# A change to a kernel

A Trainium2 kernel in raw Bass for eight cores. Each change is traced through the code before it is run; then its result is given, and at the end why.

## The inputs

From the reference program:

~~~python
kernel_name = 'mk_seq_preln_d1_jaxref_4096_3ba95e'
def setup_inputs(seed: int = 0):
    np.random.seed(seed)
    _w = jnp.asarray
    def _L0_attn_setup():
        import jax, jax.numpy as jnp
        import numpy as np
        B, S, H = (1, 2048, 4096)
        NH = 32
        Q_LORA, KV_LORA = (1536, 512)
        QK_NOPE, QK_ROPE = (128, 64)
        Q_HEAD = QK_NOPE + QK_ROPE
        V_HEAD = 128
        key = jax.random.key(seed)
        ks = jax.random.split(key, 12)
        def lin(k, out_d, in_d):
            s = 1.0 / np.sqrt(in_d)
            return jax.random.uniform(k, (out_d, in_d), jnp.float32, -s, s)
        return {'hidden_size': jax.random.normal(ks[0], (B, S, H), jnp.float32), 'Wq_c': lin(ks[1], Q_LORA, H), 'bq_c': jnp.zeros((Q_LORA,), jnp.float32), 'Wq_up': lin(ks[2], NH * Q_HEAD, Q_LORA), 'bq_up': jnp.zeros((NH * Q_HEAD,), jnp.float32), 'Wkv_c': lin(ks[3], KV_LORA + QK_ROPE, H), 'bkv_c': jnp.zeros((KV_LORA + QK_ROPE,), jnp.float32), 'Wkv_up': lin(ks[4], NH * (QK_NOPE + V_HEAD), KV_LORA), 'bkv_up': jnp.zeros((NH * (QK_NOPE + V_HEAD),), jnp.float32), 'Wo': lin(ks[5], H, V_HEAD), 'bo': jnp.zeros((H,), jnp.float32)}
    _L0_attn_in = _L0_attn_setup()
    def _L0_ffn_setup():
        import jax, jax.numpy as jnp
        import numpy as np
        B_, S, D_IN, D_OUT = (4, 2048, 4096, 4096)
        N, RANK, ALPHA = (8, 16, 32)
        SCALE = ALPHA / RANK
        key = jax.random.key(seed)
        kx, ka, kb, kw, kbias = jax.random.split(key, 5)
        x = jax.random.normal(kx, (B_, S, D_IN), dtype=jnp.float32)
        lora_A = jax.random.normal(ka, (N, RANK, D_IN), dtype=jnp.float32) * (1.0 / np.sqrt(D_IN))
        lora_B = jax.random.normal(kb, (N, D_OUT, RANK), dtype=jnp.float32) * (1.0 / np.sqrt(RANK))
        W = jax.random.normal(kw, (D_OUT, D_IN), dtype=jnp.float32) * (1.0 / np.sqrt(D_IN))
        bias = jax.random.normal(kbias, (D_OUT,), dtype=jnp.float32) * 0.01
        lora_weights = jnp.full((N,), 1.0 / N, dtype=jnp.float32)
        return {'x': x, 'lora_A': lora_A, 'lora_B': lora_B, 'W': W, 'bias': bias, 'lora_weights': lora_weights}
    _L0_ffn_in = _L0_ffn_setup()
    _d = {
        "L0_attn_hidden_size": _L0_attn_in["hidden_size"],
        "L0_attn_Wq_c": _L0_attn_in["Wq_c"],
        "L0_attn_bq_c": _L0_attn_in["bq_c"],
        "L0_attn_Wq_up": _L0_attn_in["Wq_up"],
        "L0_attn_bq_up": _L0_attn_in["bq_up"],
        "L0_attn_Wkv_c": _L0_attn_in["Wkv_c"],
        "L0_attn_bkv_c": _L0_attn_in["bkv_c"],
        "L0_attn_Wkv_up": _L0_attn_in["Wkv_up"],
        "L0_attn_bkv_up": _L0_attn_in["bkv_up"],
        "L0_attn_Wo": _L0_attn_in["Wo"],
        "L0_attn_bo": _L0_attn_in["bo"],
        "L0_ffn_lora_A": _L0_ffn_in["lora_A"],
        "L0_ffn_lora_B": _L0_ffn_in["lora_B"],
        "L0_ffn_W": _L0_ffn_in["W"],
        "L0_ffn_bias": _L0_ffn_in["bias"],
        "L0_ffn_lora_weights": _L0_ffn_in["lora_weights"],
    }
    _x0 = _d["L0_attn_hidden_size"]
    _d["L0_attn_hidden_size"] = jax.random.normal(jax.random.fold_in(jax.random.key(seed), 1), (1, 8192, 4096), dtype=_x0.dtype)
    del _x0
    return _d
~~~

## The kernel

This version passes the check below. Parts that the changes do not touch are left out, as marked.

~~~python
import math
import numpy as np
import concourse.bass as bass
import concourse.mybir as mybir
from concourse.bass_utils import run_bass_kernel_spmd
from contextlib import ExitStack
F32 = mybir.dt.float32
BF16 = mybir.dt.bfloat16
AF = mybir.ActivationFunctionType
ALU = mybir.AluOpType
AX = mybir.AxisListType
NCORE = 8
S = 8192
D = 4096
TOK = 1024
NPAIR = 16
NH = 32
NST = 32
QL = 1536
QH = 192
NOPE = 128
VH = 128
ISQ = 1.0 / math.sqrt(QH)
EPS = 1e-5
NTB = 16
FORDER = (4, 0, 1, 2, 3)
ST_SUM1 = 2
ST_SUM0 = 18
ST_NEGC = 24
ST_Q = (3, 5, 7, 11, 13, 15)
def build_nc():
    nc = bass.Bass("TRN2", target_bir_lowering=False)
    d_xT = nc.dram_tensor("xT_til", [NTB, 128, 32 * 512], F32, kind="ExternalInput")
    d_wqc = nc.dram_tensor("wqc_til", [4, 128, 32 * 384], F32, kind="ExternalInput")
    d_bqc = nc.dram_tensor("bqc_t", [128, 12], F32, kind="ExternalInput")
    d_wqup = nc.dram_tensor("wqup_til", [128, NPAIR, 12 * 384], F32, kind="ExternalInput")
    d_bqup = nc.dram_tensor("bqup_t", [128, 48], F32, kind="ExternalInput")
    d_wkvc = nc.dram_tensor("wkvc_til", [128, 32 * 576], F32, kind="ExternalInput")
    d_bkvc = nc.dram_tensor("bkvc_t", [128, 5], F32, kind="ExternalInput")
    d_wkK = nc.dram_tensor("wkK_til", [128, NH, 4 * 128], F32, kind="ExternalInput")
    d_bkK = nc.dram_tensor("bkupK_t", [128, 32], F32, kind="ExternalInput")
    d_wkV = nc.dram_tensor("wkV_til", [128, NH, 4 * 128], F32, kind="ExternalInput")
    d_bkV = nc.dram_tensor("bkvV_cols", [128, 32], F32, kind="ExternalInput")
    d_woT = nc.dram_tensor("woT", [VH, D], F32, kind="ExternalInput")
    d_bo = nc.dram_tensor("bo_t", [128, 32], F32, kind="ExternalInput")
    d_wfT = nc.dram_tensor("wffn_til", [32, 128, 32 * 128], F32, kind="ExternalInput")
    d_fb = nc.dram_tensor("ffnb_t", [128, 32], F32, kind="ExternalInput")
    d_laT = nc.dram_tensor("loraA_til", [128, 32 * 128], F32, kind="ExternalInput")
    d_lbT = nc.dram_tensor("loraBT", [128, D], F32, kind="ExternalInput")
    d_lw = nc.dram_tensor("lwrep", [128, 1], F32, kind="ExternalInput")
    d_ones = nc.dram_tensor("ones_row", [1, 128], F32, kind="ExternalInput")
    d_qcF = nc.dram_tensor("qcF_dram", [2, 128, 12 * 512], BF16)
    d_out = nc.dram_tensor("outT_c", [D, TOK], F32, kind="ExternalOutput")
    with ExitStack() as ctx:
        E = ctx.enter_context
        def sb(name, shape, dt=F32):
            return E(nc.sbuf_tensor(name, shape, dt))
        def sem(name):
            return E(nc.semaphore(name))
        sb_ones = sb("sb_ones", [1, 128])
        sb_bqc = sb("sb_bqc", [128, 12])
        sb_bqup = sb("sb_bqup", [128, 48])
        sb_bkvc = sb("sb_bkvc", [128, 5])
        sb_bkK = sb("sb_bkK", [128, 32])
        sb_bkV = sb("sb_bkV", [128, 32])
        sb_lw = sb("sb_lw", [128, 1])
        sb_coef = sb("sb_coef", [128, 1])
        sb_bvsum = sb("sb_bvsum", [128, 1])
        sb_invd = sb("sb_invd", [128, 128])
        sb_neg1 = sb("sb_neg1", [128, 1], BF16)
        sb_nws = sb("sb_nws", [128, 5])
        sb_nwq = sb("sb_nwq", [128, 12])
        sb_invd_bf = sb("sb_invd_bf", [128, 128], BF16)
        sb_neg1f = sb("sb_neg1f", [128, 1])
        sb_bo = sb("sb_bo", [128, 32])
        sb_fb = sb("sb_fb", [128, 32])
        sb_bres = sb("sb_bres", [128, 32])
        sb_nwf = sb("sb_nwf", [128, 33])
        sb_onef = sb("sb_onef", [128, 128])
        sb_kmx = sb("sb_kmx", [128, 17])
        sb_qmx = sb("sb_qmx", [128, 6])
        sb_qmax = sb("sb_qmax", [128, 1])
        sb_kmax = sb("sb_kmax", [128, 1])
        sb_qm = sb("sb_qm", [1, 1])
        sb_km = sb("sb_km", [1, 1])
        sb_cqk = sb("sb_cqk", [1, 1])
        sb_negc_col = sb("sb_negc_col", [128, 2])
        AR_N = 51456
        OS_BASE = AR_N - 1536
        arena = sb("arena", [128, AR_N])
        class Carver:
            def __init__(self, base=0, limit=AR_N):
                self.off = base
                self.limit = limit
            def take(self, nfree, dtype):
                ef32 = nfree if dtype == F32 else (nfree + 1) // 2
                ef32 = (ef32 + 15) & ~15
                assert self.off + ef32 <= self.limit
                ap = arena[:, self.off:self.off + ef32]
                self.off += ef32
                if dtype == BF16:
                    ap = ap.bitcast(BF16)[:, 0:nfree]
                return ap
        ps = E(nc.psum_tensor("ps", [128, 4096], F32))
        def bank(b):
            return ps[:, b * 512:(b + 1) * 512]
        B = Carver()
        b_kvn = [B.take(S, BF16) for _ in range(4)]
        b_rope = B.take(S // 2, BF16)
        AB = B.off
        A = Carver(AB)
# ... lines 112 to 122 left out
        def a_wq(buf, dc):
            o = 2048 + 3072 * buf + (dc % 8) * 384
            return b_kvn[dc // 8][:, o:o + 384]
        B = Carver(a_x0, a_x0 + 4 * 2048)
# ... lines 127 to 132 left out
        B = Carver(AB, a_x0)
# ... lines 134 to 136 left out
        B = Carver(a_x0 + 4 * 2048, OS_BASE)
# ... lines 138 to 144 left out
        b_osum = arena[:, OS_BASE:OS_BASE + 1024]
        b_osbf = arena[:, OS_BASE + 1024:OS_BASE + 1536].bitcast(BF16)
        C = Carver(0, 16384)
        c_la = C.take(32 * 128, BF16).rearrange("p (c f) -> p c f", c=32)
        c_x2b_hi = [C.take(TOK, BF16) for _ in range(16)]
        c_ring = [C.take(TOK, F32) for _ in range(6)]
        C = Carver(AB, AB + 4096)
        c_wf = [C.take(32 * 128, BF16).rearrange("p (c f) -> p c f", c=32) for _ in range(2)]
        C = Carver(a_x0, a_x0 + 3072 + 2304)
        c_xE = [C.take(TOK, F32) for _ in range(3)]
        c_woT = C.take(D, BF16)
        C = Carver(a_x0 + 8192, a_x0 + 8192 + 4096)
        c_xV = [C.take(TOK, F32) for _ in range(4)]
        C = Carver(a_x0 + 8192, a_x0 + 8192 + 4096)
        c_wf += [C.take(32 * 128, BF16).rearrange("p (c f) -> p c f", c=32) for _ in range(2)]
        C = Carver(16384, AB)
        c_lb = C.take(D, BF16)
        C = Carver(AB + 4096, a_x0)
        c_x2b = [C.take(TOK, BF16) for _ in range(8)]
        c_ws = [C.take(128, F32) for _ in range(2)]
        C = Carver(a_x0 + 3072 + 2304, a_x0 + 8192)
        c_m = C.take(TOK, F32)
        c_rs = C.take(TOK, F32)
        C = Carver(a_x0 + 8192 + 4096, OS_BASE)
        c_x2b += [C.take(TOK, BF16) for _ in range(8)]
        c_x2b += c_x2b_hi
        c_sq = [C.take(TOK, F32) for _ in range(2)]
        c_acc = C.take(TOK, F32)
        c_t1 = [C.take(512, F32) for _ in range(2)]
        c_t2 = [C.take(512, F32) for _ in range(2)]
        c_hT = C.take(TOK, BF16)
        c_outs = c_sq[0][:, 0:512], c_sq[0][:, 512:1024], c_sq[1][:, 0:512], c_sq[1][:, 512:1024]
        def c_xT(i):
            return c_xV[i] if i < 4 else c_xE[i - 4] if i < 7 else c_ring[(i - 7) % 6]
        s_const = sem("s_const")
        s_xc = [sem(f"s_xc{i}") for i in range(8)]
# ... lines 181 to 188 left out
        s_wqup = sem("s_wqup")
        s_la = sem("s_la")
        s_lb = sem("s_lb")
        s_wo = sem("s_wo")
        s_xT = [sem(f"s_xT{i}") for i in range(13)]
        s_wf = [sem(f"s_wf{i}") for i in range(4)]
        s_out = [sem(f"s_out{i}") for i in range(4)]
        a_set = sem("a_set")
        w1_set = sem("w1_set")
        nws_mm = sem("nws_mm")
# ... lines 199 to 217 left out
        up_mm = sem("up_mm")
        nc_mm = sem("nc_mm")
        sc_mm = sem("sc_mm")
        pv_mm = sem("pv_mm")
        sum_mm = sem("sum_mm")
        op_mm = sem("op_mm")
        mean_mm = sem("mean_mm")
        eq2_mm = sem("eq2_mm")
        la_mm = sem("la_mm")
        nw_mm = sem("nw_mm")
        fr_mm = sem("fr_mm")
        ff_mm = sem("ff_mm")
        wf_rd = sem("wf_rd")
        v_coef = sem("v_coef")
        v_bvsum = sem("v_bvsum")
        q_ev = sem("q_ev")
        up_ev = sem("up_ev")
        os_zero = sem("os_zero")
        rope_mx = sem("rope_mx")
        q_gmax = sem("q_gmax")
        q_max = sem("q_max")
        k_tmax = sem("k_tmax")
        k_max = sem("k_max")
        g_q = sem("g_q")
        g_k = sem("g_k")
# ... lines 243 to 251 left out
        o_add = sem("o_add")
        os_b = sem("os_b")
        os_bf = sem("os_bf")
        bres = sem("bres")
        x2_ev = sem("x2_ev")
        sq2_rdy = sem("sq2_rdy")
        sq2_add = sem("sq2_add")
        m2_cp = sem("m2_cp")
        nmm2 = sem("nmm2")
        var2 = sem("var2")
        std2 = sem("std2")
        rs2 = sem("rs2")
        ws_red = sem("ws_red")
        nw_ev = sem("nw_ev")
        ht_a = sem("ht_a")
        ht_ev = sem("ht_ev")
        ff_a = sem("ff_a")
        ff_b = sem("ff_b")
        fr_ev = sem("fr_ev")
        fo = sem("fo")
        def ev_kv(tb, k):
            return (tb * 5 if tb < 2 else 24 + tb * 5) + k + 1
        def ev_q(j):
            return 10 + j + 1
        def xc(tb, c):
            n = tb * 4 + c
            return n % 8, 16 * (n // 8 + 1)
        def wait_phase_a(e):
            e.wait_ge(ev_fin, ev_kv(NTB - 1, 4))
            e.wait_ge(kv_mm, 5 * NTB)
            e.wait_ge(rope_lo, NTB)
            for i in range(2):
                e.wait_ge(s_rdup[i], 16 * NTB // 2)
            for i in range(2):
                e.wait_ge(s_qcst[i], 16 * 12)
        def wait_phase_b(e):
            e.wait_ge(os_bf, 1)
            e.wait_ge(pv_mm, NH * NST)
            e.wait_ge(p_exp, NH * NST * 2)
            e.wait_ge(up_ev, NH * 32)
        def wait_block_14(e):
            e.wait_ge(kv_mm, 5 * 15)
            e.wait_ge(sq_add, 31 * 15)
        def qev(p, g):
            return 8 * p + 4 * (g // 3) + (1, 2, 4)[g % 3]
        def up_bank(u):
            return bank(u % 4) if u < 32 else bank(6)
        order8 = [("q", 0, g) for g in range(6)] + [("negc", 0)]
        for h in range(NH):
            if h > 0:
                order8.append(("sum", 2 * h - 1))
            if h % 2 == 1 and h < NH - 1:
                order8 += [("q", (h + 1) // 2, g) for g in range(6)]
            order8.append(("sum", 2 * h))
# ... lines 306 to 308 left out
        def wait_bank8(e, use):
            i = order8.index(use)
            if i == 0:
                return
            last = order8[i - 1]
            if last[0] == "q":
                e.wait_ge(q_ev, qev(last[1], last[2]))
            elif last[0] == "negc":
                e.wait_ge(negc, last[1] + 1)
            else:
                e.wait_ge(rcp, last[1] + 1)
        def sync_prog(y):
# ... lines 321 to 324 left out
            def dup_rope(tb):
                y.wait_ge(ev_fin, ev_kv(tb, 0))
                y.dma_start(out=b_rope[64:128, tb * 256:tb * 256 + 256], in_=a_rst[tb % 2][0:64, :]).then_inc(s_rdup[tb % 2], 16)
# ... lines 328 to 336 left out
            def load_qch(p, half):
                y.dma_start(out=b_qch, in_=bass.AP(d_qcF, half * (128 * 12 * 512),
                                                   [[12 * 512, 128], [512, 12], [1, 512]])).then_inc(s_qch[half], 16)
            def dup_q_rope(p, half):
                y.wait_ge(q_ev, qev(p, 3 * half + 2))
                cols = slice(half * 512, half * 512 + 512)
                q0, q1 = b_Qr[2 * p % 3], b_Qr[(2 * p + 1) % 3]
                y.dma_start(out=q0[64:128, cols], in_=q0[0:64, cols]).then_inc(s_qdup, 16)
                y.dma_start(out=q1[0:64, cols], in_=q1[64:128, cols]).then_inc(s_qdup, 16)
# ... lines 346 to 358 left out
            def load_xT(i):
                slot = i if i < 7 else 7 + (i - 7) % 6
                y.dma_start(out=c_xT(i).rearrange("p (a b) -> p a b", a=2),
                            in_=bass.AP(d_xT, (i % 32) * 512, [[32 * 512, 128], [128 * 32 * 512, 2], [1, 512]])
                            ).then_inc(s_xT[slot], 16)
# ... lines 364 to 368 left out
            for i in range(13, 64):
                if i - 6 < 32:
                    y.wait_ge(x2_ev, i - 6 + 1)
                else:
                    y.wait_ge(fr_ev, 2 * (i - 6 - 32 + 1))
                load_xT(i)
            for i in range(4):
                y.wait_ge(s_out[i], 16 * 16)
        def gpsimd_prog(g):
            g.dma_start(out=a_w[:, :, 0:576], in_=d_wkvc.ap().rearrange("p (c f) -> p c f", c=32)).then_inc(s_wkvc, 16)
            g.memset(a_w[:, :, 576:577], 1.0).then_inc(w1_set, 1)
            def load_x(n):
                g.dma_start(out=a_x[n % 8].rearrange("p c f -> p (c f)"),
                            in_=bass.AP(d_xT, (n // 4) * (128 * 32 * 512) + (n % 4) * 4096, [[32 * 512, 128], [1, 4096]])
                            ).then_inc(s_xc[n % 8], 16)
            def load_wq(pas):
                for l in range(4):
                    o = 2048 + 3072 * (pas % 2)
                    g.dma_start(out=b_kvn[l][:, o:o + 3072],
                                in_=bass.AP(d_wqc, pas * (128 * 32 * 384) + l * 3072, [[32 * 384, 128], [1, 3072]])
                                ).then_inc(s_wqc[pas % 2], 16)
# ... lines 390 to 405 left out
            def load_wk(h):
                g.dma_start(out=b_wkK[h % 2], in_=bass.AP(d_wkK, h * 512, [[NH * 512, 128], [128, 4], [1, 128]])).then_inc(s_wkK[h % 2], 16)
                g.dma_start(out=b_wkV[h % 2], in_=bass.AP(d_wkV, h * 512, [[NH * 512, 128], [128, 4], [1, 128]])).then_inc(s_wkV[h % 2], 16)
            def load_wqup(p):
                g.dma_start(out=b_wqup, in_=bass.AP(d_wqup, p * (12 * 384), [[NPAIR * 12 * 384, 128], [384, 12], [1, 384]])).then_inc(s_wqup, 16)
# ... lines 411 to 414 left out
            for h in range(NH):
# ... lines 416 to 421 left out
                if h % 2 == 0:
                    g.wait_ge(q_max, h // 2 + 1)
                    g.tensor_reduce(sb_qm[:, :], sb_qmax[:, :], AX.C, ALU.max).then_inc(g_q, 1)
                g.wait_ge(k_max, h + 1)
                g.tensor_reduce(sb_km[:, :], sb_kmax[:, :], AX.C, ALU.max).then_inc(g_k, 1)
                if h % 2 == 0 and h // 2 + 1 < NPAIR:
                    g.wait_ge(q_mm, 6 * (h // 2 + 1))
                    load_wqup(h // 2 + 1)
            def load_wf(o):
                g.dma_start(out=c_wf[o % 4].rearrange("p c f -> p (c f)"),
                            in_=bass.AP(d_wfT, o * (128 * 32 * 128), [[32 * 128, 128], [1, 32 * 128]])).then_inc(s_wf[o % 4], 16)
            g.wait_ge(q_mm, 6 * NPAIR)
            g.wait_ge(up_mm, 32 * NH)
            g.wait_ge(sc_mm, 2 * NST * (NH - 1))
            g.dma_start(out=c_woT, in_=d_woT.ap()).then_inc(s_wo, 16)
            g.dma_start(out=c_la.rearrange("p c f -> p (c f)"), in_=d_laT.ap()).then_inc(s_la, 16)
            load_wf(0)
            load_wf(1)
            g.wait_ge(sc_mm, 2 * NST * NH)
            g.dma_start(out=c_lb, in_=d_lbT.ap()).then_inc(s_lb, 16)
            g.wait_ge(x2_ev, 4)
            load_wf(2)
            load_wf(3)
            for o in range(4, 32):
                g.wait_ge(wf_rd, o - 3)
                g.wait_ge(ws_red, o - 4 + 2)
                load_wf(o)
        def scalar_prog(s):
            def squares(tb, c):
                slot, val = xc(tb, c)
                s.wait_ge(s_xc[slot], val)
                for d in range(8):
                    dc = c * 8 + d
                    if dc >= 2:
                        s.wait_ge(sq_add, tb * 31 + max(dc - 2, 1))
                    elif tb > 0:
                        s.wait_ge(sq_add, (tb - 1) * 31 + 30 + dc)
                    s.activation(a_sq[dc % 2], a_x[slot][:, d, :], AF.Square).then_inc(sq_rdy, 1)
            def copy_row(tb):
                s.wait_ge(kv_mm, tb * 5 + 1)
                if tb >= 2:
                    s.wait_ge(ev1, ev_kv(tb - 2, 4) if tb >= 4 else ev_q(23))
                s.copy(a_m[tb % 2][64:65, :], bank(4)[64:65, :]).then_inc(row_cp, 1)
            def copy_mean(tb):
                s.wait_ge(sb_mm, tb + 1)
                s.copy(a_m[tb % 2], bank(5)).then_inc(m_cp, 1)
            def root_rs(tb):
                s.wait_ge(var_r, tb + 1)
                s.activation(a_rs[tb % 2], a_rs[tb % 2], AF.Sqrt).then_inc(std_r, 1)
            def finish_kv(tb, k):
# ... lines 472 to 475 left out
                if f == 4:
# ... lines 477 to 481 left out
                    s.activation(a_rst[tb % 2][0:64, :].rearrange("p (j k) -> p j k", k=128), t[:, :, 1, :],
                                 AF.Identity, bias=sb_bkvc[0:64, 4:5]).then_inc(ev_fin, 1)
                else:
                    s.activation(b_kvn[f][:, cols], a_t[(n - 1) % 2], AF.Identity,
                                 bias=sb_bkvc[:, f:f + 1]).then_inc(ev_fin, 1)
            def finish_q(j):
                n = ev_q(j)
                fg = (j // 6) * 3 + j % 3
                s.wait_ge(ev2, n)
                if j >= 2:
                    s.wait_ge(s_qcst[j % 2], 16 * (j // 2))
                s.activation(a_qcst[j % 2], a_t[(n - 1) % 2], AF.Identity, bias=sb_bqc[:, fg:fg + 1]).then_inc(ev_fin, 1)
# ... lines 494 to 520 left out
            def evict_up(u):
                h, i = u // 32, u % 32
                s.wait_ge(up_mm, u + 1)
                if i < 16:
                    if i == 0 and h >= 2:
                        s.wait_ge(sc_mm, 2 * NST * (h - 1))
                    s.activation(b_K[h % 2][:, i * 512:i * 512 + 512], up_bank(u), AF.Identity,
                                 bias=sb_bkK[:, h:h + 1]).then_inc(up_ev, 1)
                else:
                    if i == 16 and h >= 2:
                        s.wait_ge(pv_mm, NST * (h - 1))
                    s.copy(b_V[h % 2][:, (i - 16) * 512:(i - 16) * 512 + 512], up_bank(u)).then_inc(up_ev, 1)
# ... lines 533 to 548 left out
            for dc in range(32):
# ... lines 550 to 552 left out
                s.activation(c_sq[dc % 2], c_x2b[dc], AF.Square).then_inc(sq2_rdy, 1)
            s.wait_ge(mean_mm, 1)
            s.copy(c_m, ps[:, 0:1024]).then_inc(m2_cp, 1)
            s.wait_ge(var2, 1)
            s.activation(c_rs, c_rs, AF.Sqrt).then_inc(std2, 1)
            for i in range(64):
                s.wait_ge(fo, i + 1)
                s.dma_start(out=d_out[(i // 2) * 128:(i // 2) * 128 + 128, (i % 2) * 512:(i % 2) * 512 + 512],
                            in_=c_outs[i % 4]).then_inc(s_out[i % 4], 16)
        def vector_prog(v):
            v.wait_ge(s_const, 16 * 9)
            v.tensor_scalar(sb_coef[:, :], sb_lw[:, :], scalar1=2.0, scalar2=None, op0=ALU.mult).then_inc(v_coef, 1)
            v.reduce_sum(sb_bvsum[:, :], sb_bkV[:, :], AX.X).then_inc(v_bvsum, 1)
            v.memset(sb_invd[:, :], 1.0 / D).then_inc(a_set, 1)
            v.memset(sb_neg1[:, :], -1.0).then_inc(a_set, 1)
            v.memset(sb_onef[:, :], 1.0).then_inc(a_set, 1)
            v.memset(sb_invd_bf[:, :], 1.0 / D).then_inc(a_set, 1)
            v.memset(sb_neg1f[:, :], -1.0).then_inc(a_set, 1)
            v.tensor_tensor(sb_bres[:, :], sb_bo[:, :], sb_fb[:, :], ALU.add).then_inc(bres, 1)
            def add_squares(tb, c):
                for d in range(8):
                    dc = c * 8 + d
                    if dc == 0:
                        continue
                    v.wait_ge(sq_rdy, tb * 32 + dc + 1)
                    if dc == 1:
                        if tb > 0:
                            v.wait_ge(eq_mm, tb)
                        v.tensor_tensor(a_acc, a_sq[0], a_sq[1], ALU.add).then_inc(sq_add, 1)
                    else:
                        v.wait_ge(sq_add, tb * 31 + dc - 1)
                        v.tensor_tensor(a_acc, a_acc, a_sq[dc % 2], ALU.add).then_inc(sq_add, 1)
            def scales(tb):
                m, rs = a_m[tb % 2], a_rs[tb % 2]
                v.wait_ge(m_cp, tb + 1)
                if tb >= 2:
                    v.wait_ge(ev2, ev_kv(tb - 2, 4) if tb >= 4 else ev_q(23))
                v.scalar_tensor_tensor(rs, m, -1.0, m, op0=ALU.mult, op1=ALU.mult).then_inc(nm2, 1)
                v.wait_ge(nm2, tb + 1)
                v.wait_ge(eq_mm, tb + 1)
                v.scalar_tensor_tensor(rs, bank(6), EPS, rs, op0=ALU.add, op1=ALU.add).then_inc(var_r, 1)
                v.wait_ge(std_r, tb + 1)
                v.reciprocal(rs, rs).then_inc(rs_r, 1)
            def evict(n, rows, bk, nws, tb):
                t = a_t[(n - 1) % 2][0:rows, :]
                if n > 2:
                    v.wait_ge(ev_fin, n - 2)
                v.wait_ge(rs_r, tb + 1)
                v.scalar_tensor_tensor(t, a_m[tb % 2][0:rows, :], nws, bk, op0=ALU.mult, op1=ALU.add).then_inc(ev1, 1)
                v.wait_ge(ev1, n)
                v.tensor_tensor(t, t, a_rs[tb % 2][0:rows, :], ALU.mult).then_inc(ev2, 1)
            def evict_kv(tb, k):
                f = FORDER[k]
                rows = 128 if f < 4 else 64
                v.wait_ge(kv_mm, tb * 5 + k + 1)
                v.wait_ge(nws_ev, 2)
                evict(ev_kv(tb, k), rows, bank(f)[0:rows, :], sb_nws[0:rows, f:f + 1], tb)
# ... lines 610 to 643 left out
            def evict_q(p, g):
# ... lines 645 to 659 left out
                for i, (q, r) in enumerate(parts):
                    v.tensor_scalar(q[r, cols], bank(7)[r, :], scalar1=sb_bqup[r, 3 * p + qch:3 * p + qch + 1], scalar2=ISQ,
                                    op0=ALU.add, op1=ALU.mult).then_inc(q_ev, 1)
                for i, (q, r) in enumerate(parts):
                    v.wait_ge(q_ev, n + i + 1)
                    v.tensor_reduce(sb_qmx[r, g:g + 1], q[r, cols], AX.X, ALU.max, apply_absolute_value=True).then_inc(q_gmax, 1)
            def pair_max(p):
                v.wait_ge(q_gmax, 8 * p + 8)
                if p > 0:
                    v.wait_ge(g_q, p)
                v.tensor_reduce(sb_qmax[:, :], sb_qmx[:, :], AX.X, ALU.max).then_inc(q_max, 1)
            def k_tile_max(h, i):
                v.wait_ge(up_ev, 32 * h + i + 1)
                if h > 0:
                    v.wait_ge(k_max, h)
                v.tensor_reduce(sb_kmx[:, i:i + 1], b_K[h % 2][:, i * 512:i * 512 + 512], AX.X, ALU.max,
                                apply_absolute_value=True).then_inc(k_tmax, 1)
            def head_max(h):
                v.wait_ge(k_tmax, 16 * h + 16)
                v.wait_ge(rope_mx, 1)
                if h > 0:
                    v.wait_ge(g_k, h)
                v.tensor_reduce(sb_kmax[:, :], sb_kmx[:, :], AX.X, ALU.max).then_inc(k_max, 1)
            def bound(h):
                v.wait_ge(g_q, h // 2 + 1)
                v.wait_ge(g_k, h + 1)
                if h > 0:
                    v.wait_ge(nc_mm, h)
                v.tensor_tensor(sb_cqk[:, :], sb_qm[:, :], sb_km[:, :], ALU.mult).then_inc(cqk1, 1)
                v.wait_ge(cqk1, h + 1)
                v.tensor_scalar(sb_cqk[:, :], sb_cqk[:, :], scalar1=-float(QH), scalar2=-45.0,
                                op0=ALU.mult, op1=ALU.max).then_inc(cqk2, 1)
            def shift(h):
                v.wait_ge(nc_mm, h + 1)
                if h >= 2:
                    v.wait_ge(p_exp, 2 * NST * (h - 1))
                v.tensor_copy(sb_negc_col[:, h % 2:h % 2 + 1], bank(7)[:, 0:1]).then_inc(negc, 1)
            def epilogue(e):
                v.wait_ge(sum_mm, e + 1)
                v.reciprocal(b_fold, bank(7)).then_inc(rcp, 1)
                v.wait_ge(rcp, e + 1)
                v.wait_ge(pv_mm, 16 * (e + 1))
                v.tensor_tensor(b_fold, bank(4 + e % 2), b_fold, ALU.mult).then_inc(o_mul, 1)
                v.wait_ge(o_mul, e + 1)
                v.wait_ge(os_zero, 1)
                o = b_osum[:, (e % 2) * 512:(e % 2) * 512 + 512]
                if e > 1:
                    v.wait_ge(o_add, e - 1)
                v.tensor_tensor(o, o, b_fold, ALU.add).then_inc(o_add, 1)
            def row_sums(n):
                e, i = n // 16, n % 16
                pa, pb = b_P[n % 3][:, 0:1024], b_P[n % 3][:, 1024:2048]
                v.wait_ge(p_exp, 2 * n + 2)
                if i == 0:
                    if e > 0:
                        v.wait_ge(fold, e)
                    v.tensor_tensor(b_acc, pa, pb, ALU.add).then_inc(p_add, 1)
                else:
                    if i > 1:
                        v.wait_ge(acc_add, 15 * e + i - 1)
                    v.tensor_tensor(b_Ps, pa, pb, ALU.add).then_inc(p_add, 1)
                    v.wait_ge(p_add, n + 1)
                    v.tensor_tensor(b_acc, b_acc, b_Ps, ALU.add).then_inc(acc_add, 1)
                if i == 15:
                    v.wait_ge(acc_add, 15 * (e + 1))
                    if e > 0:
                        v.wait_ge(o_add, e)
                    v.tensor_tensor(b_fold, b_acc[:, 0:512], b_acc[:, 512:1024], ALU.add).then_inc(fold, 1)
            for g in range(3):
                evict_q(0, g)
            v.tensor_reduce(sb_kmx[:, 16:17], b_rope, AX.X, ALU.max, apply_absolute_value=True).then_inc(rope_mx, 1)
            for i in range(16):
                k_tile_max(0, i)
# ... lines 733 to 738 left out
            for h in range(NH):
                for st in range(NST):
# ... lines 741 to 743 left out
                    if st == ST_SUM1 and h > 0:
                        epilogue(2 * h - 1)
                    if st in ST_Q and h % 2 == 1 and h + 1 < NH:
                        evict_q((h + 1) // 2, ST_Q.index(st))
                    if st == ST_SUM0:
# ... lines 749 to 760 left out
            v.wait_ge(o_add, 2 * NH)
            v.tensor_scalar(b_osum, b_osum, scalar1=sb_bvsum[:, :], scalar2=None, op0=ALU.add).then_inc(os_b, 1)
            v.wait_ge(os_b, 1)
            v.tensor_copy(b_osbf, b_osum).then_inc(os_bf, 1)
            wait_phase_b(v)
            def add_squares2(dc):
                v.wait_ge(sq2_rdy, dc + 1)
                if dc == 1:
                    v.tensor_tensor(c_acc, c_sq[0], c_sq[1], ALU.add).then_inc(sq2_add, 1)
                else:
                    v.wait_ge(sq2_add, dc - 1)
                    v.tensor_tensor(c_acc, c_acc, c_sq[dc % 2], ALU.add).then_inc(sq2_add, 1)
            for dc in range(32):
                v.wait_ge(op_mm, dc + 1)
                v.wait_ge(s_xT[dc if dc < 7 else 7 + (dc - 7) % 6], 16 if dc < 7 else 16 * ((dc - 7) // 6 + 1))
                v.scalar_tensor_tensor(c_x2b[dc], ps[:, 3072:4096], sb_bo[:, dc:dc + 1], c_xT(dc),
                                       op0=ALU.add, op1=ALU.add).then_inc(x2_ev, 1)
                if dc >= 2:
                    add_squares2(dc - 1)
            add_squares2(31)
            v.wait_ge(m2_cp, 1)
            v.scalar_tensor_tensor(c_rs, c_m, -1.0, c_m, op0=ALU.mult, op1=ALU.mult).then_inc(nmm2, 1)
            v.wait_ge(nmm2, 1)
            v.wait_ge(eq2_mm, 1)
            v.scalar_tensor_tensor(c_rs, ps[:, 3072:4096], EPS, c_rs, op0=ALU.add, op1=ALU.add).then_inc(var2, 1)
            def sum_weights(n, w):
                if n >= 2:
                    v.wait_ge(nw_mm, n - 1)
                v.tensor_reduce(c_ws[n % 2], w.rearrange("p c f -> p f c"), AX.X, ALU.add).then_inc(ws_red, 1)
            def copy_sums(n):
                v.wait_ge(nw_mm, n + 1)
                v.tensor_copy(sb_nwf[:, n:n + 1], bank(7)[:, n:n + 1]).then_inc(nw_ev, 1)
            v.wait_ge(s_la, 16)
            sum_weights(0, c_la)
            v.wait_ge(std2, 1)
            v.reciprocal(c_rs, c_rs).then_inc(rs2, 1)
            copy_sums(0)
            v.wait_ge(la_mm, 1)
            v.wait_ge(nw_ev, 1)
            v.scalar_tensor_tensor(c_acc, c_m, sb_nwf[:, 0:1], ps[:, 1024:2048], op0=ALU.mult, op1=ALU.add).then_inc(ht_a, 1)
            v.wait_ge(ht_a, 1)
            v.wait_ge(v_coef, 1)
            v.tensor_scalar(c_hT, c_acc, scalar1=sb_coef[:, :], scalar2=None, op0=ALU.mult).then_inc(ht_ev, 1)
            v.wait_ge(s_wf[0], 16)
            sum_weights(1, c_wf[0])
            for o in range(32):
                if o + 1 < 32:
                    v.wait_ge(s_wf[(o + 1) % 4], 16 * ((o + 1) // 4 + 1))
                    sum_weights(o + 2, c_wf[(o + 1) % 4])
                copy_sums(o + 1)
                for j in range(2):
                    n = 2 * o + j
                    half = slice(j * 512, j * 512 + 512)
                    if n >= 2:
                        v.wait_ge(fo, n - 1)
                    v.wait_ge(fr_mm, n + 1)
                    v.wait_ge(bres, 1)
                    v.wait_ge(s_xT[7 + (25 + o) % 6], 16 * ((25 + o) // 6 + 1))
                    v.scalar_tensor_tensor(c_t2[j], bank(6), sb_bres[:, o:o + 1], c_xT(32 + o)[:, half],
                                           op0=ALU.add, op1=ALU.add).then_inc(fr_ev, 1)
                    v.wait_ge(ff_mm, n + 1)
                    v.wait_ge(nw_ev, o + 2)
                    v.scalar_tensor_tensor(c_t1[j], c_m[:, half], sb_nwf[:, o + 1:o + 2], bank((2 * o + 4) % 6 + j),
                                           op0=ALU.mult, op1=ALU.add).then_inc(ff_a, 1)
                    v.wait_ge(ff_a, n + 1)
                    v.wait_ge(rs2, 1)
                    v.tensor_tensor(c_t1[j], c_t1[j], c_rs[:, half], ALU.mult).then_inc(ff_b, 1)
                    v.wait_ge(ff_b, n + 1)
                    v.wait_ge(fr_ev, n + 1)
                    if n >= 4:
                        v.wait_ge(s_out[n % 4], 16 * (n // 4))
                    v.tensor_tensor(c_outs[n % 4], c_t1[j], c_t2[j], ALU.add).then_inc(fo, 1)
        def tensor_prog(t):
            def kv_block(tb, k):
                f = FORDER[k]
                rows = 128 if f < 4 else 65
                if tb > 0:
                    t.wait_ge(ev1, ev_q(20 + f) if tb == 2 and f < 4 else ev_kv(tb - 1, k))
                for dc in range(32):
                    slot, val = xc(tb, dc // 8)
                    if k == 0 and dc % 8 == 0:
                        t.wait_ge(s_xc[slot], val)
                    mm = t.matmul(bank(f)[0:rows, :], a_w[:, dc, f * 128:f * 128 + rows], a_x[slot][:, dc % 8, :],
                                  start=(dc == 0), stop=(dc == 31))
                    if k == 4 and tb >= 2 and dc in (7, 15, 23):
                        mm.then_inc(x_rd, 1)
                mm.then_inc(kv_mm, 1)
            def weight_sums(col, rows, chunks):
                for dc in range(32):
                    mm = t.matmul(bank(7)[0:rows, col:col + 1], chunks(dc), sb_neg1[:, :], start=(dc == 0), stop=(dc == 31))
                return mm
            t.wait_ge(s_const, 16 * 9)
            t.wait_ge(a_set, 5)
            t.wait_ge(s_wkvc, 16)
            t.wait_ge(w1_set, 1)
            for f in range(5):
                rows = 128 if f < 4 else 64
                mm = weight_sums(f, rows, lambda dc: a_w[:, dc, f * 128:f * 128 + rows])
            mm.then_inc(nws_mm, 1)
            for tb in range(NTB):
                kv_block(tb, 0)
                kv_block(tb, 1)
                t.wait_ge(row_cp, tb + 1)
                if tb > 0:
                    t.wait_ge(m_cp, tb)
                t.matmul(bank(5), sb_invd[64:65, :], a_m[tb % 2][64:65, :], start=True, stop=True).then_inc(sb_mm, 1)
                t.wait_ge(sq_add, (tb + 1) * 31)
                if tb > 0:
                    t.wait_ge(var_r, tb)
                t.matmul(bank(6), sb_invd[:, :], a_acc, start=True, stop=True).then_inc(eq_mm, 1)
                for k in (2, 3, 4):
                    kv_block(tb, k)
                if tb == 1:
                    for j in range(24):
# ... lines 875 to 878 left out
                        if qtb == 0:
                            t.wait_ge(nws_ev, 2 + fg)
                            weight_sums(8 + fg, 128, lambda dc: a_wq(pas % 2, dc)[:, fi * 128:fi * 128 + 128]).then_inc(nws_mm, 1)
                        t.wait_ge(ev1, ev_kv(1, j + 1) if j < 4 else ev_q(j - 4))
                        for dc in range(32):
                            mm = t.matmul(bank(j % 4), a_wq(pas % 2, dc)[:, fi * 128:fi * 128 + 128],
                                          a_x[qtb * 4 + dc // 8][:, dc % 8, :], start=(dc == 0), stop=(dc == 31))
                            if pas == 3 and fi == 2 and dc in (7, 15, 23):
                                mm.then_inc(x_rd, 1)
                        mm.then_inc(qc_mm, 1)
            def q_group(p, g):
                half, qch = g // 3, g % 3
                if qch == 0:
                    t.wait_ge(s_qch[half], 16 * (p + 1))
                t.wait_ge(s_wqup, 16 * (p + 1))
                wait_bank8(t, ("q", p, g))
                for ql in range(12):
                    mm = t.matmul(bank(7), b_wqup[:, ql, qch * 128:qch * 128 + 128], b_qch[:, ql, :],
                                  start=(ql == 0), stop=(ql == 11))
                mm.then_inc(q_mm, 1)
            def up_tile(u):
                h, i = u // 32, u % 32
# ... lines 901 to 913 left out
                else:
                    for c in range(4):
                        k = (i - 16) * 512 + c * 128
                        for lat in range(4):
                            mm = t.matmul(bk[:, c * 128:c * 128 + 128], b_kvn[lat][:, k:k + 128], b_wkV[h % 2][:, lat, :],
                                          start=(lat == 0), stop=(lat == 3))
                mm.then_inc(up_mm, 1)
            def shift_mm(h):
                t.wait_ge(cqk2, h + 1)
                wait_bank8(t, ("negc", h))
                t.matmul(bank(7)[:, 0:1], sb_ones[:, :], sb_cqk[:, :], start=True, stop=True).then_inc(nc_mm, 1)
            def sums_mm(e):
                t.wait_ge(fold, e + 1)
                wait_bank8(t, ("sum", e))
                t.matmul(bank(7), sb_onef[:, :], b_fold, start=True, stop=True).then_inc(sum_mm, 1)
            def scores(n):
                h, st = n // NST, n % NST
# ... lines 931 to 946 left out
            def values(n):
                h, st = n // NST, n % NST
                e, i = n // 16, st % 16
                if i == 0 and e >= 2:
                    t.wait_ge(o_mul, e - 1)
                t.wait_ge(p_exp, 2 * n + 2)
                for j in range(4):
                    mm = t.matmul(bank(4 + e % 2), b_V[h % 2][:, (4 * i + j) * 128:(4 * i + j) * 128 + 128],
                                  b_P[n % 3][:, j * 512:j * 512 + 512], start=(i == 0 and j == 0), stop=(i == 15 and j == 3))
                mm.then_inc(pv_mm, 1)
            for g in range(3):
                q_group(0, g)
# ... lines 959 to 966 left out
            for h in range(NH):
                for st in range(NST):
# ... lines 969 to 972 left out
                    if h + 1 < NH:
                        up_tile((h + 1) * 32 + st)
                    if st == ST_SUM1 and h > 0:
                        sums_mm(2 * h - 1)
                    if st in ST_Q and h % 2 == 1 and h + 1 < NH:
                        q_group((h + 1) // 2, ST_Q.index(st))
                    if st == ST_SUM0:
                        sums_mm(2 * h)
                    if st == ST_NEGC and h + 1 < NH:
                        shift_mm(h + 1)
            values(NH * NST - 1)
            sums_mm(2 * NH - 1)
            wait_phase_b(t)
            def attention_out(dc):
                if dc > 0:
                    t.wait_ge(x2_ev, dc)
                for j in range(2):
                    mm = t.matmul(bank(6 + j), c_woT[:, dc * 128:dc * 128 + 128], b_osbf[:, j * 512:j * 512 + 512],
                                  start=True, stop=True)
                mm.then_inc(op_mm, 1)
            def use_x2(dc):
                t.wait_ge(x2_ev, dc + 1)
                for b, w, done in ((0, sb_invd_bf[:, :], mean_mm), (2, c_la[:, dc, :], la_mm), (4, c_wf[0][:, dc, :], wf_rd)):
                    for j in range(2):
                        mm = t.matmul(bank(b + j), w, c_x2b[dc][:, j * 512:j * 512 + 512], start=(dc == 0),
                                      stop=(dc == 31 and b < 4))
                    if dc == 31:
                        mm.then_inc(done, 1)
            t.wait_ge(s_wo, 16)
            attention_out(0)
            t.wait_ge(s_la, 16)
            t.wait_ge(s_wf[0], 16)
            for dc in range(1, 32):
                attention_out(dc)
                use_x2(dc - 1)
            use_x2(31)
            t.wait_ge(sq2_add, 31)
            for j in range(2):
                mm = t.matmul(bank(6 + j), sb_invd[:, :], c_acc[:, j * 512:j * 512 + 512], start=True, stop=True)
            mm.then_inc(eq2_mm, 1)
            def row_sums(n):
                t.wait_ge(ws_red, n + 1)
                if n == 0:
                    t.wait_ge(var2, 1)
                t.matmul(bank(7)[:, n:n + 1], c_ws[n % 2], sb_neg1f[:, :], start=True, stop=True).then_inc(nw_mm, 1)
            def ffn(o):
                b = (2 * o + 4) % 6
                t.wait_ge(s_wf[o % 4], 16 * (o // 4 + 1))
                if o == 1:
                    t.wait_ge(m2_cp, 1)
                elif o == 2:
                    t.wait_ge(ht_a, 1)
                for j in range(2):
                    if o >= 3:
                        t.wait_ge(ff_a, 2 * (o - 3) + j + 1)
                    for dc in range(32):
                        mm = t.matmul(bank(b + j), c_wf[o % 4][:, dc, :], c_x2b[dc][:, j * 512:j * 512 + 512],
                                      start=(dc == 0), stop=False)
                    if o == 1 and j == 0:
                        row_sums(0)
                mm.then_inc(wf_rd, 1)
            def lora(o):
                b = (2 * o + 4) % 6
                for j in range(2):
                    t.matmul(bank(b + j), c_lb[:, o * 128:o * 128 + 128], c_hT[:, j * 512:j * 512 + 512],
                             start=False, stop=True).then_inc(ff_mm, 1)
            def residual(o, j):
                n = 2 * o + j
                if n > 0:
                    t.wait_ge(fr_ev, n)
                else:
                    t.wait_ge(var2, 1)
                t.matmul(bank(6), c_woT[:, o * 128:o * 128 + 128], b_osbf[:, j * 512:j * 512 + 512],
                         start=True, stop=True).then_inc(fr_mm, 1)
            ffn(1)
            t.wait_ge(s_lb, 16)
            t.wait_ge(ht_ev, 1)
            lora(0)
            lora(1)
            for o in range(32):
                row_sums(o + 1)
                residual(o, 0)
                if o + 2 < 32:
                    ffn(o + 2)
                    lora(o + 2)
                residual(o, 1)
        with nc.Block() as block:
            block.tensor(tensor_prog)
            block.vector(vector_prog)
            block.scalar(scalar_prog)
            block.gpsimd(gpsimd_prog)
            block.sync(sync_prog)
    return nc
def _stage(inputs):
    g = lambda k: np.asarray(inputs[k], np.float32)
    X = g("L0_attn_hidden_size").reshape(S, D)
    Wq_c = g("L0_attn_Wq_c")
    bq_c = g("L0_attn_bq_c")
# ... lines 1071 to 1083 left out
    C = np.ascontiguousarray
    PERM, KPERM, VPERM = [], [], []
# ... lines 1086 to 1122 left out
    XT = X.reshape(NTB, 512, 32, 128).transpose(0, 3, 2, 1).reshape(NTB, 128, 32 * 512)
# ... lines 1124 to 1129 left out
def kernel(**inputs):
    in_maps = _stage(inputs)
    nc = build_nc()
    res = run_bass_kernel_spmd(nc, in_maps, core_ids=list(range(NCORE)))
    out = np.concatenate([np.asarray(res.results[c]["outT_c"]).T for c in range(NCORE)], axis=0)
    return out.reshape(1, S, D).astype(np.float32)
~~~

## The check

Each version is built for the chip and then run in the instruction-level simulator with its race detector on. The run must end, and the outputs must be finite and agree with the reference within bounds. A version can fail by a data race, a semaphore race, a deadlock, NaN or inf, wrong values, a read of memory that it has not written, or a refusal by the build. The simulator fills memory that was never written with NaN and refuses most reads of bytes that still belong to an earlier tile.

## Change 1, to the kernel above

~~~diff
--- before.py
+++ after.py
@@ -71,7 +71,6 @@
         sb_nws = sb("sb_nws", [128, 5])
         sb_nwq = sb("sb_nwq", [128, 12])
         sb_invd_bf = sb("sb_invd_bf", [128, 128], BF16)
-        sb_neg1f = sb("sb_neg1f", [128, 1])
         sb_bo = sb("sb_bo", [128, 32])
         sb_fb = sb("sb_fb", [128, 32])
         sb_bres = sb("sb_bres", [128, 32])
@@ -161,7 +160,6 @@
         c_lb = C.take(D, BF16)
         C = Carver(AB + 4096, a_x0)
         c_x2b = [C.take(TOK, BF16) for _ in range(8)]
-        c_ws = [C.take(128, F32) for _ in range(2)]
         C = Carver(a_x0 + 3072 + 2304, a_x0 + 8192)
         c_m = C.take(TOK, F32)
         c_rs = C.take(TOK, F32)
@@ -227,7 +225,6 @@
         nw_mm = sem("nw_mm")
         fr_mm = sem("fr_mm")
         ff_mm = sem("ff_mm")
-        wf_rd = sem("wf_rd")
         v_coef = sem("v_coef")
         v_bvsum = sem("v_bvsum")
         q_ev = sem("q_ev")
@@ -261,7 +258,6 @@
         var2 = sem("var2")
         std2 = sem("std2")
         rs2 = sem("rs2")
-        ws_red = sem("ws_red")
         nw_ev = sem("nw_ev")
         ht_a = sem("ht_a")
         ht_ev = sem("ht_ev")
@@ -443,8 +439,7 @@
             load_wf(2)
             load_wf(3)
             for o in range(4, 32):
-                g.wait_ge(wf_rd, o - 3)
-                g.wait_ge(ws_red, o - 4 + 2)
+                g.wait_ge(nw_mm, o - 2)
                 load_wf(o)
         def scalar_prog(s):
             def squares(tb, c):
@@ -567,7 +562,6 @@
             v.memset(sb_neg1[:, :], -1.0).then_inc(a_set, 1)
             v.memset(sb_onef[:, :], 1.0).then_inc(a_set, 1)
             v.memset(sb_invd_bf[:, :], 1.0 / D).then_inc(a_set, 1)
-            v.memset(sb_neg1f[:, :], -1.0).then_inc(a_set, 1)
             v.tensor_tensor(sb_bres[:, :], sb_bo[:, :], sb_fb[:, :], ALU.add).then_inc(bres, 1)
             def add_squares(tb, c):
                 for d in range(8):
@@ -783,15 +777,9 @@
             v.wait_ge(nmm2, 1)
             v.wait_ge(eq2_mm, 1)
             v.scalar_tensor_tensor(c_rs, ps[:, 3072:4096], EPS, c_rs, op0=ALU.add, op1=ALU.add).then_inc(var2, 1)
-            def sum_weights(n, w):
-                if n >= 2:
-                    v.wait_ge(nw_mm, n - 1)
-                v.tensor_reduce(c_ws[n % 2], w.rearrange("p c f -> p f c"), AX.X, ALU.add).then_inc(ws_red, 1)
             def copy_sums(n):
                 v.wait_ge(nw_mm, n + 1)
                 v.tensor_copy(sb_nwf[:, n:n + 1], bank(7)[:, n:n + 1]).then_inc(nw_ev, 1)
-            v.wait_ge(s_la, 16)
-            sum_weights(0, c_la)
             v.wait_ge(std2, 1)
             v.reciprocal(c_rs, c_rs).then_inc(rs2, 1)
             copy_sums(0)
@@ -801,12 +789,7 @@
             v.wait_ge(ht_a, 1)
             v.wait_ge(v_coef, 1)
             v.tensor_scalar(c_hT, c_acc, scalar1=sb_coef[:, :], scalar2=None, op0=ALU.mult).then_inc(ht_ev, 1)
-            v.wait_ge(s_wf[0], 16)
-            sum_weights(1, c_wf[0])
             for o in range(32):
-                if o + 1 < 32:
-                    v.wait_ge(s_wf[(o + 1) % 4], 16 * ((o + 1) // 4 + 1))
-                    sum_weights(o + 2, c_wf[(o + 1) % 4])
                 copy_sums(o + 1)
                 for j in range(2):
                     n = 2 * o + j
@@ -850,7 +833,7 @@
                     mm = t.matmul(bank(7)[0:rows, col:col + 1], chunks(dc), sb_neg1[:, :], start=(dc == 0), stop=(dc == 31))
                 return mm
             t.wait_ge(s_const, 16 * 9)
-            t.wait_ge(a_set, 5)
+            t.wait_ge(a_set, 4)
             t.wait_ge(s_wkvc, 16)
             t.wait_ge(w1_set, 1)
             for f in range(5):
@@ -992,11 +975,11 @@
                 mm.then_inc(op_mm, 1)
             def use_x2(dc):
                 t.wait_ge(x2_ev, dc + 1)
-                for b, w, done in ((0, sb_invd_bf[:, :], mean_mm), (2, c_la[:, dc, :], la_mm), (4, c_wf[0][:, dc, :], wf_rd)):
+                for b, w, done in ((0, sb_invd_bf[:, :], mean_mm), (2, c_la[:, dc, :], la_mm), (4, c_wf[0][:, dc, :], None)):
                     for j in range(2):
                         mm = t.matmul(bank(b + j), w, c_x2b[dc][:, j * 512:j * 512 + 512], start=(dc == 0),
                                       stop=(dc == 31 and b < 4))
-                    if dc == 31:
+                    if dc == 31 and b < 4:
                         mm.then_inc(done, 1)
             t.wait_ge(s_wo, 16)
             attention_out(0)
@@ -1011,10 +994,20 @@
                 mm = t.matmul(bank(6 + j), sb_invd[:, :], c_acc[:, j * 512:j * 512 + 512], start=True, stop=True)
             mm.then_inc(eq2_mm, 1)
             def row_sums(n):
-                t.wait_ge(ws_red, n + 1)
                 if n == 0:
                     t.wait_ge(var2, 1)
-                t.matmul(bank(7)[:, n:n + 1], c_ws[n % 2], sb_neg1f[:, :], start=True, stop=True).then_inc(nw_mm, 1)
+                for dc in range(32):
+                    w = c_la[:, dc, :] if n == 0 else c_wf[(n - 1) % 4][:, dc, :]
+                    mm = t.matmul(bank(7)[:, n:n + 1], w, sb_neg1[:, :], start=(dc == 0), stop=(dc == 31))
+                mm.then_inc(nw_mm, 1)
+            def residual(o, j):
+                n = 2 * o + j
+                if n > 0:
+                    t.wait_ge(fr_ev, n)
+                else:
+                    t.wait_ge(var2, 1)
+                t.matmul(bank(6), c_woT[:, o * 128:o * 128 + 128], b_osbf[:, j * 512:j * 512 + 512],
+                         start=True, stop=True).then_inc(fr_mm, 1)
             def ffn(o):
                 b = (2 * o + 4) % 6
                 t.wait_ge(s_wf[o % 4], 16 * (o // 4 + 1))
@@ -1028,34 +1021,28 @@
                     for dc in range(32):
                         mm = t.matmul(bank(b + j), c_wf[o % 4][:, dc, :], c_x2b[dc][:, j * 512:j * 512 + 512],
                                       start=(dc == 0), stop=False)
-                    if o == 1 and j == 0:
-                        row_sums(0)
-                mm.then_inc(wf_rd, 1)
+                    if j == 0 and o > 1:
+                        residual(o - 2, 1)
+                row_sums(o + 1)
             def lora(o):
                 b = (2 * o + 4) % 6
                 for j in range(2):
                     t.matmul(bank(b + j), c_lb[:, o * 128:o * 128 + 128], c_hT[:, j * 512:j * 512 + 512],
                              start=False, stop=True).then_inc(ff_mm, 1)
-            def residual(o, j):
-                n = 2 * o + j
-                if n > 0:
-                    t.wait_ge(fr_ev, n)
-                else:
-                    t.wait_ge(var2, 1)
-                t.matmul(bank(6), c_woT[:, o * 128:o * 128 + 128], b_osbf[:, j * 512:j * 512 + 512],
-                         start=True, stop=True).then_inc(fr_mm, 1)
+            row_sums(0)
+            row_sums(1)
             ffn(1)
             t.wait_ge(s_lb, 16)
             t.wait_ge(ht_ev, 1)
             lora(0)
             lora(1)
             for o in range(32):
-                row_sums(o + 1)
                 residual(o, 0)
                 if o + 2 < 32:
                     ffn(o + 2)
                     lora(o + 2)
-                residual(o, 1)
+                else:
+                    residual(o, 1)
         with nc.Block() as block:
             block.tensor(tensor_prog)
             block.vector(vector_prog)
~~~

### Trace

1. The diff, hunk by hunk.
   - `sb_neg1f` is removed (SBUF, 4 bytes a partition).
   - `c_ws` is removed (two 128-wide fp32 tiles).
   - Semaphores `wf_rd` and `ws_red` are removed.
   - gpsimd: the gate for `load_wf(o)`, o = 4..31, becomes `nw_mm >= o - 2`.
   - vector: the memset of `sb_neg1f` goes, so the printed `a_set` total drops from 5 to 4.
   - vector: `sum_weights` and its waits on `s_la` and `s_wf` go; the `copy_sums` calls stay.
   - tensor: the `a_set` wait becomes 4.
   - tensor: `use_x2` no longer increments on banks 4/5.
   - tensor: `row_sums(n)` becomes 32 matmuls over `c_la` or `c_wf[(n - 1) % 4]` into column n of bank 7.
   - tensor: `residual` is moved up. `residual(o - 2, 1)` now runs between the halves of `ffn(o)`, and `row_sums(o + 1)` runs at its end. `row_sums(0)` and `row_sums(1)` come before `ffn(1)`.

2. Removed names. The printed uses of `sb_neg1f`, `c_ws`, `wf_rd` and `ws_red` all leave with the diff. The four remaining `a_set` increments are invd, neg1, onef and invd_bf, and the tensor wait of 4 covers all four. Whether a left-out line waits on `a_set` at 5 cannot be seen.

3. Operands of the new matmul. The stationary `w` is [128,128] bf16, the moving `sb_neg1[:, :]` is [128,1] bf16, and the output is a [128,1] fp32 column in PSUM. `weight_sums` has the same form. K = 128, M = 128, N = 1, and the output lies in one bank. `sb_neg1` is written by a memset counted in `a_set`. The operands are legal.

4. Are the weights present when read? `row_sums(0)` reads `c_la`, after `t.wait_ge(s_la, 16)`. `row_sums(1)` reads `c_wf[0]`, after `t.wait_ge(s_wf[0], 16)`. For n = 3, `row_sums(3)` closes `ffn(2)`, which waited on `s_wf[2]` at 16. For n = 32, it closes `ffn(31)`, which waited on `s_wf[3]` at 16*8 = 128. In each case the tile summed is the one that `ffn` just used.

5. Could `load_wf` overwrite a tile too early? Load 4 overwrites tile 0 and waits `nw_mm >= 2`, which `row_sums(1)` raises. That follows every `use_x2` read of `c_wf[0]`. Load 20 overwrites tile 16 and waits for 18, raised by `row_sums(17)` at the end of `ffn(16)`. Load 31 waits for 29, raised by `row_sums(28)` at the end of `ffn(27)`. The Trainium skill's TensorE page states that matmuls start and complete in program order, so the increment on the last matmul covers the earlier reads. DVE no longer reads these tiles, so `nw_mm` alone is enough.

6. Is there a deadlock from moving `residual`?
   - `ffn(2)`, in loop trip o = 0, runs j = 0 and then `residual(0, 1)`, which waits `fr_ev >= 1`. DVE reaches that after `copy_sums(1)` (`nw_mm >= 2`, already raised) and `fr_mm >= 1` from `residual(0, 0)`.
   - `ffn(3)` waits `ff_a >= 1`, which needs `ff_mm >= 1` from `lora(0)` and `nw_ev >= 2`; both come earlier. Its j = 1 half waits `ff_a >= 2`, which needs `fr_mm >= 2` from `residual(0, 1)`, issued in `ffn(2)`.
   - At trip 15, `ffn(17)` holds `residual(15, 1)`, which waits `fr_ev >= 31`. DVE supplies it after `residual(15, 0)`.
   - At trips 30 and 31 the `else` branch issues `residual(o, 1)`.
   The sequence of residuals is still 0..63 in order. No cycle appears.

7. Accumulation in banks 4 and 5. `use_x2` leaves those groups open and `lora(0)` adds to them. The new `start=True` matmuls go to bank 7, and the moved residual's go to bank 6. The skill's PSUM page says that a first matmul clears bits only in its own bank, so the banks 4/5 groups and the `ffn` groups keep theirs. In bank 7, clearing bits leaves the data of finished columns in place. Values are not at risk from this.

8. Bank 7 against earlier readers. `eq2_mm` writes banks 6 and 7, and DVE reads them under `var2`. `row_sums(0)` waits `var2 >= 1`, and everything later on the tensor queue follows it. This edge holds.

9. Bank 7 between `row_sums(0)`, `copy_sums(0)` and `row_sums(1)`. DVE runs `v.wait_ge(nw_mm, n + 1)` and then `v.tensor_copy(sb_nwf[:, n:n + 1], bank(7)[:, n:n + 1])`. For n = 0 it may start once `nw_mm` is 1 and `std2` and the reciprocal are done. The tensor queue now reads `row_sums(0)`, `row_sums(1)`, `ffn(1)`. Does anything hold `row_sums(1)` until `nw_ev` is 1? Its only wait is `if n == 0: t.wait_ge(var2, 1)`, which does not apply to n = 1. `nw_mm` orders the read after `row_sums(0)` only. So 32 TensorE writes to bank 7, column 1, stand unordered with a DVE read of bank 7, column 0, across all four quadrants.

10. Was this pair ordered before? Yes. Before the change, `row_sums(0)` was inside `ffn(1)`, and `row_sums(1)` came in the loop after `t.wait_ge(ht_ev, 1)`, which DVE raises after `copy_sums(0)`. Later, `row_sums(o + 2)` followed `residual(o, 1)`, whose `fr_ev` wait at 2o + 1 lies after `copy_sums(o + 1)` in DVE's FIFO. The diff drops both edges.

11. Do the disjoint columns make it harmless? The PSUM page says that a TensorE write with a VectorE read on one bank × quadrant is a collision at disjoint columns too, and that a semaphore must guard by bank × quadrant. As to overlap in time: after `var2`, ACT's Sqrt over 1024 columns and DVE's reciprocal take roughly a microsecond or more each. Meanwhile PE runs 64 small matmuls with weight loads, so overlap is plausible.

12. Later trips. `row_sums(2)` ends `ffn(1)`, before the `ht_ev` wait, so `copy_sums(0)` does not order with it either. At trip o = 9, `ffn(11)` ends with `row_sums(12)`. DVE's `copy_sums(11)` follows `fo` for n = 19, which needs `residual(9, 1)` from the middle of the same `ffn(11)`. The only fresh DVE wait there, `fr_ev >= 19`, is met in DVE's o = 9 trip, before `copy_sums(11)`. The j = 1 wait, `ff_a >= 18`, is older still. So the gap recurs on every trip, and only the length of the j = 1 half separates the two.

13. Weighing. Loads, counts, legality and values close. The remaining fault is bank 7: a TensorE write and a VectorE read that no semaphore orders, first met at `copy_sums(0)` against `row_sums(1)`. The forecast is a PSUM bank conflict reported as a data race. The doubt is whether the detector judges by bank or by bytes, since the columns differ.

Verdict before the run: it fails with a data race (chance of passing: 22 in 100).

### Result

The version failed with a data race.

~~~text
PsumBankConflict: PSUM bank conflict (core 0): DVE READ(ps) and the earlier PE WRITE(ps) both use PSUM bank 7, partitions 0-31, and nothing orders them: the earlier instruction is PE instruction #28002 and engine DVE is only synchronized with PE instructions through #27970.
Prior Instruction I-33098 :  PE Matmult out=[dt.float32@ps_set+3585:[[4096, 128], [1, 1]]] in=[dt.bfloat16@sb_neg1_set:[[1, 128], [1, 1]], dt.bfloat16@arena_set+40832:[[102912, 128], [1, 128]]] start_tensor_calc=False stop_tensor_calc=True tile_size=(128, 128) tile_position=(0, 0)  update:S[nw_mm]++1
Current Instruction I-47279 : DVE TensorCopy out=[dt.float32@sb_nwf_set:[[33, 128], [1, 1]]] in=[dt.float32@ps_set+3584:[[4096, 128], [1, 1]]]  update:S[nw_ev]++1
~~~

## Trying a fix

Steps 9 and 12 found this fault. The PE write is the last matmul of `row_sums(1)`, column 1 (`ps_set+3585`), #28002; DVE's `copy_sums(0)` reads column 0 and is synchronized only through #27970, 32 instructions earlier. Every `row_sums(n)` above 0 needs `nw_ev >= n`.

~~~diff
--- before.py
+++ after.py
@@ -997,4 +997,6 @@
                 if n == 0:
                     t.wait_ge(var2, 1)
+                else:
+                    t.wait_ge(nw_ev, n)
                 for dc in range(32):
                     w = c_la[:, dc, :] if n == 0 else c_wf[(n - 1) % 4][:, dc, :]
~~~

Each group in bank 7 now starts after the previous column is copied, while `nw_mm` holds each copy behind its own group. The risk is a deadlock. `row_sums(o + 3)`, at the end of `ffn(o + 2)`, needs `copy_sums(o + 2)`, which needs DVE's trip o; its `residual(o, 1)` and `lora(o)` are already issued. The last case, `row_sums(32)`, needs trip 29 and also closes. A fault hidden behind the first remains a small doubt. Chance of passing: 91 in 100.

The patched version passed the check.

The pass bears out the cause: with `nw_ev` awaited, no bank 7 conflict is left; the patched version was not run on a chip. The patch cures the fault. It adds order in one direction only, and gives up overlap: `row_sums(1)`, and `ffn(1)` behind it, now wait for `copy_sums(0)`, which stands behind the Sqrt and the reciprocal.

## Why change 1 failed

A TensorE write and a VectorE read need a semaphore by bank × quadrant, disjoint columns included; the rule comes from the PSUM page of the Trainium skill. Before the change, `t.wait_ge(ht_ev, 1)` and later the `fr_ev` waits supplied that order. A chip would be harmed if the two overlapped in time: `PSUM_COLLISION` and wrong data read. That overlap is not run.

The trace in hindsight. Step 9 decided it, and step 10 correctly names two lost edges.

Step 12 has one overstatement, "So the gap recurs on every trip": trips 30 and 31 issue no `ffn`, hence no `row_sums`, so it recurs on trips 0 to 29. The patched version closes those too, through `nw_ev`. The last sentence of step 4 holds for n of 2 and more: `c_la` and `c_wf[0]`, which `row_sums(0)` and `row_sums(1)` sum, were last used by `use_x2`, not by `ffn`. Its conclusion, that the weights are present, stands.

The doubt in step 13, bank or bytes, is settled: the check objects at different columns. Step 11's timing is an estimate, not run. Step 2 leaves `a_set` waits in left-out lines open; the later pass, with no change to `a_set`, shows no hang from them.

To carry over. When a matmul is moved earlier on the PE queue, check that it is still ordered after every earlier VectorE or ScalarE access to the same PSUM bank and quadrant, by its own wait or through a chain of other waits. Here those accesses were the copies of the previous columns. A semaphore from PE to DVE orders only the other direction, and disjoint columns do not lift the rule.
